# Filler matmuls in the idle stretches of the TensorE tail for the last group

A Trainium2 kernel in raw Bass, reviewed for correctness before it was run.

## The reference

~~~python
import numpy as np
import jax
import jax.numpy as jnp
def _softmax(x, axis=-1):
    return jax.nn.softmax(x, axis=axis)
def _gelu(x):
    return jax.nn.gelu(x, approximate=True)
def _silu(x):
    return jax.nn.silu(x)
def _sigmoid(x):
    return jax.nn.sigmoid(x)
def _layernorm(x, axis=-1, eps=1e-05):
    m = jnp.mean(x, axis=axis, keepdims=True)
    v = jnp.var(x, axis=axis, keepdims=True)
    return (x - m) / jnp.sqrt(v + eps)
def _scatter_add(tgt, idx, src, axis=0):
    return tgt.at[idx].add(src)
def _segment_sum(src, seg, n):
    return jax.ops.segment_sum(src, seg, n)
kernel_name = 'mk_flamingo_gated_d1_seqx_r4_9c292c'
def setup_inputs(seed: int=0):
    np.random.seed(seed)
    _w = jnp.asarray
    def _rec_inputs():
        import jax
        import jax.numpy as jnp
        _rk = jax.random.key(seed)
        x = 7.22e-05 + 1 * jax.random.normal(jax.random.fold_in(_rk, 1), (16, 128, 256), jnp.float32)
        _lenS = 128 - jax.random.randint(jax.random.fold_in(_rk, 7), (16,), 0, max(1, 128 // 4) + 1, jnp.int32)
        _lenS2 = 128 - jax.random.randint(jax.random.fold_in(_rk, 8), (16,), 0, max(1, 128 // 4) + 1, jnp.int32)
        _ctx_1024P = jax.random.normal(jax.random.fold_in(_rk, 11), (16, 16, 256), jnp.float32)
        _ctx_1024c = jax.random.dirichlet(jax.random.fold_in(_rk, 511), 0.3 * jnp.ones((16,), jnp.float32), (16, 128))
        _ctx_1024t = jnp.einsum('bsk,bkd->bsd', _ctx_1024c, _ctx_1024P)
        _ctx_1024t = _ctx_1024t * jax.lax.rsqrt(jnp.mean(jnp.square(_ctx_1024t)) + 1e-12) * 0.953939
        ctx_1024 = -1.52775e-05 + 0.999936 * (_ctx_1024t + 0.3 * jax.random.normal(jax.random.fold_in(_rk, 611), (16, 128, 256), jnp.float32))
        _validS = jnp.arange(128)[None, :] < _lenS[:, None]
        _validS2 = jnp.arange(128)[None, :] < _lenS2[:, None]
        _causal = jnp.tril(jnp.ones((128, 128), dtype=bool))
        mask_BxS2_bk0 = jnp.logical_not(jnp.broadcast_to(_validS2[:, :], (16, 128)))
        _g = jax.random.normal(jax.random.fold_in(_rk, 9001), (2, 1), jnp.float32)
        _g = jnp.sign(_g) * jnp.maximum(jnp.abs(_g), 1.0) + (_g == 0) * 1.0
        g_xattn = _g[0]
        g_ffn = _g[1]
        return (x, ctx_1024, mask_BxS2_bk0, g_xattn, g_ffn)
    x, ctx_1024, mask_BxS2_bk0, g_xattn, g_ffn = _rec_inputs()
    def _L0_xattn_setup():
        import jax, jax.numpy as jnp
        import numpy as np
        D_MODEL = 256
        N_HEADS = 1
        HEAD_DIM = D_MODEL // N_HEADS
        N, LEN_Q, LEN_IN = (8, 256, 1024)
        key = jax.random.key(seed)
        ks = jax.random.split(key, 7)
        s = 1.0 / np.sqrt(D_MODEL)
        return {'query': jax.random.normal(ks[0], (N, LEN_Q, D_MODEL), dtype=jnp.float32), 'input_flatten': jax.random.normal(ks[1], (N, LEN_IN, D_MODEL), dtype=jnp.float32), 'input_padding_mask': jax.random.randint(ks[2], (N, LEN_IN), 0, 2).astype(bool), 'Wq': jax.random.normal(ks[3], (D_MODEL, D_MODEL), dtype=jnp.float32) * s, 'bq': jnp.zeros((D_MODEL,), dtype=jnp.float32), 'Wk': jax.random.normal(ks[4], (D_MODEL, D_MODEL), dtype=jnp.float32) * s, 'bk': jnp.zeros((D_MODEL,), dtype=jnp.float32), 'Wo': jax.random.normal(ks[5], (D_MODEL, D_MODEL), dtype=jnp.float32) * s, 'bo': jnp.zeros((D_MODEL,), dtype=jnp.float32)}
    _L0_xattn_all = _L0_xattn_setup()
    _L0_xattn_in = {k: v for k, v in _L0_xattn_all.items() if k in ('Wq', 'bq', 'Wk', 'bk', 'Wo', 'bo')}
    del _L0_xattn_all
    def _L0_ffn_setup():
        import jax, jax.numpy as jnp
        import numpy as np
        MAX_VAL = 100.0
        key = jax.random.key(seed)
        k1, k2, k3 = jax.random.split(key, 3)
        B, S, D_IN, D_OUT = (4, 2048, 256, 256)
        x = jax.random.normal(k1, (B, S, D_IN), dtype=jnp.float32)
        weights = jax.random.normal(k2, (D_OUT, D_IN), dtype=jnp.float32)
        scale = jnp.ones((D_OUT,), dtype=jnp.float32)
        bias = jax.random.normal(k3, (D_OUT,), dtype=jnp.float32)
        return {'x': x, 'weights': weights, 'scale': scale, 'bias': bias}
    _L0_ffn_all = _L0_ffn_setup()
    _L0_ffn_in = {k: v for k, v in _L0_ffn_all.items() if k in ('weights', 'scale', 'bias')}
    del _L0_ffn_all
    return {'x': x, 'ctx_1024': ctx_1024, 'mask_BxS2_bk0': mask_BxS2_bk0, 'g_xattn': g_xattn, 'g_ffn': g_ffn, 'L0_xattn_Wq': _L0_xattn_in['Wq'], 'L0_xattn_bq': _L0_xattn_in['bq'], 'L0_xattn_Wk': _L0_xattn_in['Wk'], 'L0_xattn_bk': _L0_xattn_in['bk'], 'L0_xattn_Wo': _L0_xattn_in['Wo'], 'L0_xattn_bo': _L0_xattn_in['bo'], 'L0_ffn_weights': _L0_ffn_in['weights'], 'L0_ffn_scale': _L0_ffn_in['scale'], 'L0_ffn_bias': _L0_ffn_in['bias']}
def reference(x, ctx_1024, mask_BxS2_bk0, g_xattn, g_ffn, L0_xattn_Wq, L0_xattn_bq, L0_xattn_Wk, L0_xattn_bk, L0_xattn_Wo, L0_xattn_bo, L0_ffn_weights, L0_ffn_scale, L0_ffn_bias):
    import jax
    import jax.numpy as jnp
    def _L0_xattn_ref(query, input_flatten, input_padding_mask, Wq, bq, Wk, bk, Wo, bo):
        import jax, jax.numpy as jnp
        import numpy as np
        D_MODEL = 256
        N_HEADS = 1
        HEAD_DIM = D_MODEL // N_HEADS
        N, LEN_Q, LEN_IN = (8, 256, 1024)
        n, len_q, _ = query.shape
        len_in = input_flatten.shape[1]
        Q = (query @ Wq.T + bq).reshape(n, len_q, N_HEADS, HEAD_DIM).transpose(0, 2, 1, 3)
        K = (input_flatten @ Wk.T + bk).reshape(n, len_in, N_HEADS, HEAD_DIM).transpose(0, 2, 1, 3)
        scores = jnp.einsum('nhqd,nhkd->nhqk', Q, K)
        scores = jnp.where(input_padding_mask[:, None, None, :], -jnp.inf, scores)
        attn = jax.nn.softmax(scores, axis=-1)
        V = jnp.broadcast_to(input_flatten[:, None], (n, N_HEADS, len_in, D_MODEL))
        out = jnp.einsum('nhql,nhld->nhqd', attn, V)
        out = out.transpose(0, 2, 1, 3).reshape(n, len_q, D_MODEL)
        return out @ Wo.T + bo
    def _L0_ffn_ref(x, weights, scale, bias):
        import jax, jax.numpy as jnp
        import numpy as np
        MAX_VAL = 100.0
        w = (weights >= 0.0).astype(x.dtype) * 2.0 - 1.0
        y = jnp.einsum('bsi,oi->bso', x, w)
        y = y * scale + bias
        y = jnp.clip(y, -MAX_VAL, MAX_VAL)
        return y
    x = x + jnp.tanh(g_xattn[0]) * _L0_xattn_ref(_layernorm(x, axis=-1), ctx_1024, mask_BxS2_bk0, L0_xattn_Wq, L0_xattn_bq, L0_xattn_Wk, L0_xattn_bk, L0_xattn_Wo, L0_xattn_bo)
    x = x + jnp.tanh(g_ffn[0]) * _L0_ffn_ref(_layernorm(x, axis=-1), L0_ffn_weights, L0_ffn_scale, L0_ffn_bias)
    return x
_drawn_inputs = setup_inputs
def setup_inputs(seed=0):
    import zlib
    import numpy as np
    out = dict(_drawn_inputs(seed))
    spreads = {'L0_xattn_bq': (0.0, 0.1),
     'L0_xattn_bk': (0.0, 0.1),
     'L0_xattn_bo': (0.0, 0.1),
     'L0_ffn_scale': (1.0, 0.2)}
    factors = {}
    for name, (base, spread) in spreads.items():
        noise = np.random.default_rng([zlib.crc32(name.encode()), seed]).standard_normal(out[name].shape)
        drawn = base * np.exp(spread * noise) if base else spread * noise
        out[name] = jnp.asarray(drawn.astype(out[name].dtype))
    for name, factor in factors.items():
        out[name] = (out[name] * factor).astype(out[name].dtype)
    return out
~~~

## The kernel before

This version passed the check below.

~~~python
from contextlib import ExitStack
import concourse.bass as bass
from concourse import mybir
ALU = mybir.AluOpType
ACT = mybir.ActivationFunctionType
AX = mybir.AxisListType
F32 = mybir.dt.float32
F32R = mybir.dt.float32r
U8 = mybir.dt.uint8
P = 128
WARM_UP = 18
EPS = 1e-5
CLIP = 100.0
MASKED = 3.0e38
CEILING = 1.5e38
def gated_xattn_ffn(nc, x, ctx, mask, g_xattn, g_ffn, wq, bq, wk, bk, wo, bo, w_ffn, scale_ffn, bias_ffn, out):
    B, S, D = x.shape
    assert S == P and ctx.shape[1] == P
    DC = D // P
    GB = 2
    G = B // GB
    T = GB * P
    L = G - 1
    x_rows = x.rearrange("b s d -> s b d")
    ctx_rows = ctx.rearrange("b s d -> s b d")
    out_rows = out.rearrange("b s d -> s b d")
    with ExitStack() as stack:
        def sb(name, shape, dt=F32):
            return stack.enter_context(nc.sbuf_tensor(name, shape, dt))
        def sem(name):
            return stack.enter_context(nc.semaphore(name))
        def bank(name):
            return stack.enter_context(nc.psum_tensor(name, [P, 512], F32))
        xT_bank, cT_bank, k_bank, z_bank = bank("ps_xT"), bank("ps_cT"), bank("ps_K"), bank("ps_Z")
        s_banks, o_bank, f_bank = [bank("ps_S0"), bank("ps_S1")], bank("ps_O"), bank("ps_F")
        by_chunk = lambda b: b[:, :].rearrange("p (c t) -> p c t", c=DC)
        by_row = lambda b: b[:, :].rearrange("p (b d) -> p b d", b=GB)
        ps_xT, ps_cT, ps_K = by_chunk(xT_bank), by_chunk(cT_bank), by_chunk(k_bank)
        ps_Z, ps_O, ps_F = by_row(z_bank), by_row(o_bank), by_row(f_bank)
        ps_wT = by_chunk(f_bank)
        last_O, last_F = [ps_O[:, 0], k_bank[:, 0:D]], [ps_F[:, 0], z_bank[:, 0:D]]
        last_x1T = [ps_xT[:, :, 0:P], ps_cT[:, :, P:2 * P]]
        ps_S = [s[:, 0:P] for s in s_banks]
        ps_PT = [s[:, P:2 * P] for s in s_banks]
        x_sb, ctx_sb = sb("x_sb", [P, B, D]), sb("ctx_sb", [P, B, D])
        xb_sb, x1_sb, out_sb = sb("xb_sb", [P, B, D]), sb("x1_sb", [P, B, D]), sb("out_sb", [P, B, D])
        xn = sb("xn", [P, B, D])
        mask_u8, mask_add = sb("mask_u8", [P, B, P], U8), sb("mask_add", [P, B, P])
        bn_x, bn_1 = sb("bn_x", [P, B, 6]), sb("bn_1", [P, B, 6])
        mv_x, mv_1 = sb("mv_x", [P, B, 2]), sb("mv_1", [P, B, 2])
        ve_x, ve_1 = sb("ve_x", [P, B]), sb("ve_1", [P, B])
        mr_x, nmr_x = sb("mr_x", [P, B]), sb("nmr_x", [P, B])
        rstd_x, rstd_1 = sb("rstd_x", [P, B]), sb("rstd_1", [P, B])
        smin, psum_p, recip_p = sb("smin", [P, B]), sb("psum_p", [P, B]), sb("recip_p", [P, B])
        xT = sb("xT", [P, 2, DC, T])
        cT_hi, cT_lo = sb("cT_hi", [P, 2, DC, T], F32R), sb("cT_lo", [P, 2, DC, T], F32R)
        K_sb = sb("K_sb", [P, 2, DC, T])
        Z_sb = sb("Z_sb", [P, 2, GB, D])
        t_sb, p_sb, PT_sb = sb("t_sb", [P, 2, GB, P]), sb("p_sb", [P, 2, GB, P]), sb("PT_sb", [P, 2, GB, P])
        x1T_hi, x1T_lo = sb("x1T_hi", [P, 2, DC, T], F32R), sb("x1T_lo", [P, 2, DC, T], F32R)
        y_scaled, y_biased, y_clip = (sb(n, [P, 2, GB, D]) for n in ("y_scaled", "y_biased", "y_clip"))
        wq_sb, wk_sb, wo_sb = sb("wq_sb", [P, DC, D]), sb("wk_sb", [P, DC, D]), sb("wo_sb", [P, DC, D])
        wq_neg = sb("wq_neg", [P, DC, D])
        w_sb, w_sign2, w_mid = sb("w_sb", [P, DC, D]), sb("w_sign2", [P, DC, D]), sb("w_mid", [P, DC, D])
        wqk_hi, wqk_lo = sb("wqk_hi", [P, DC, D], F32R), sb("wqk_lo", [P, DC, D], F32R)
        woT_hi, woT_lo = sb("woT_hi", [P, DC, D], F32R), sb("woT_lo", [P, DC, D], F32R)
        wT = sb("wT", [P, DC, D], F32R)
        wq_sum, wq_off, w_sum, w_mean = (sb(n, [P, DC]) for n in ("wq_sum", "wq_off", "w_sum", "w_mean"))
        vec_rows = sb("vec_rows", [2 * DC, P])
        bq_mean, bk_col, u_col = sb("bq_mean", [P, DC]), sb("bk_col", [P, DC]), sb("u_col", [P, DC])
        bo_sb, bo_g = sb("bo_sb", [P, D]), sb("bo_g", [P, D])
        scale_sb, scale_g = sb("scale_sb", [P, D]), sb("scale_g", [P, D])
        bias_sb, bias_g = sb("bias_sb", [P, 1, D]), sb("bias_g", [P, 1, D])
        gates, tanh_g = sb("gates", [P, 2]), sb("tanh_g", [P, 2])
        lim_pos, lim = sb("lim_pos", [P, 1]), sb("lim", [P, 2])
        ident, minus_half = sb("ident", [P, P]), sb("minus_half", [P, GB])
        ps_vec, ps_u = o_bank[:, 0:2 * DC], o_bank[:, 16:16 + DC]
        x_loaded, ctx_loaded = [sem(f"x_loaded{g}") for g in range(G)], [sem(f"ctx_loaded{g}") for g in range(G)]
        wq_loaded, wk_loaded, vecs_loaded, wo_loaded, w_loaded = (
            sem(n) for n in ("wq_loaded", "wk_loaded", "vecs_loaded", "wo_loaded", "w_loaded"))
        gates_loaded, bo_loaded, scale_loaded, bias_loaded, mask_loaded, stored = (
            sem(n) for n in ("gates_loaded", "bo_loaded", "scale_loaded", "bias_loaded", "mask_loaded", "stored"))
        zeroed, ident_ready, half_ready, mask_ready, tanh_ready = (
            sem(n) for n in ("zeroed", "ident_ready", "half_ready", "mask_ready", "tanh_ready"))
        bo_g_ready, affine_ready, lim_pos_ready, lim_ready = (
            sem(n) for n in ("bo_g_ready", "affine_ready", "lim_pos_ready", "lim_ready"))
        wq_sum_ready, ps_vec_ready, bq_ready, bk_ready, wq_off_ready, wq_neg_ready = (
            sem(n) for n in ("wq_sum_ready", "ps_vec_ready", "bq_ready", "bk_ready", "wq_off_ready", "wq_neg_ready"))
        ps_wqk_ready, wqk_hi_ready, wqk_lo_ready, ps_u_ready, u_ready = (
            sem(n) for n in ("ps_wqk_ready", "wqk_hi_ready", "wqk_lo_ready", "ps_u_ready", "u_ready"))
        ps_woT_ready, woT_hi_ready, woT_lo_ready = (sem(n) for n in ("ps_woT_ready", "woT_hi_ready", "woT_lo_ready"))
        sign2_ready, w_sum_ready, w_mean_ready, w_mid_ready, ps_wT_ready, wT_ready = (
            sem(n) for n in ("sign2_ready", "w_sum_ready", "w_mean_ready", "w_mid_ready", "ps_wT_ready", "wT_ready"))
        xT_prod, cT_prod, K_prod, Z_prod, S_prod, PT_prod, O_prod, x1T_prod, F_prod = (
            sem(n) for n in ("xT_prod", "cT_prod", "K_prod", "Z_prod", "S_prod", "PT_prod", "O_prod", "x1T_prod", "F_prod"))
        bn_x_done, mv_x_done, ve_x_done, rstd_x_done, mr_x_done, nmr_x_done, xn_done, xb_done = (
            sem(n) for n in ("bn_x_done", "mv_x_done", "ve_x_done", "rstd_x_done", "mr_x_done", "nmr_x_done", "xn_done",
                             "xb_done"))
        bn_1_done, mv_1_done, ve_1_done, rstd_1_done = (
            sem(n) for n in ("bn_1_done", "mv_1_done", "ve_1_done", "rstd_1_done"))
        xT_done, cT_hi_done, cT_lo_done, K_done, Z_done = (
            sem(n) for n in ("xT_done", "cT_hi_done", "cT_lo_done", "K_done", "Z_done"))
        t_done, p_done, PT_done, recip_done, x1_done = (
            sem(n) for n in ("t_done", "p_done", "PT_done", "recip_done", "x1_done"))
        x1T_hi_done, x1T_lo_done, scaled_done, biased_done, clip_done, out_done, pool_clip_done, pool_out_done = (
            sem(n) for n in ("x1T_hi_done", "x1T_lo_done", "scaled_done", "biased_done", "clip_done", "out_done",
                             "pool_clip_done", "pool_out_done"))
        rows = lambda g: slice(g * GB, (g + 1) * GB)
        block = stack.enter_context(nc.Block())
        @block.sync
        def _(sp):
            def load_x(g):
                sp.dma_start(x_sb[:, rows(g), :], x_rows[:, rows(g), :]).then_inc(x_loaded[g], 16)
            def load_ctx(g):
                sp.dma_start(ctx_sb[:, rows(g), :], ctx_rows[:, rows(g), :]).then_inc(ctx_loaded[g], 16)
            sp.dma_start(wq_sb[:], wq.rearrange("(c p) d -> p c d", p=P)).then_inc(wq_loaded, 16)
            load_ctx(0)
            load_x(0)
            load_x(1)
            load_ctx(1)
            sp.dma_start(mask_u8[:], mask.rearrange("(o b) k -> o b k", o=1).to_broadcast([P, B, P])
                         ).then_inc(mask_loaded, 16)
            sp.dma_start(w_sb[:], w_ffn.rearrange("(c p) d -> p c d", p=P)).then_inc(w_loaded, 16)
            sp.dma_start(bo_sb[:], bo.rearrange("(o d) -> o d", o=1).to_broadcast([P, D])).then_inc(bo_loaded, 16)
            sp.dma_start(scale_sb[:], scale_ffn.rearrange("(o d) -> o d", o=1).to_broadcast([P, D])
                         ).then_inc(scale_loaded, 16)
            sp.dma_start(bias_sb[:, 0, :], bias_ffn.rearrange("(o d) -> o d", o=1).to_broadcast([P, D])
                         ).then_inc(bias_loaded, 16)
            for g in range(2, G):
                load_x(g)
                load_ctx(g)
            for g in range(L - 1):
                sp.wait_ge(out_done, g + 1)
                sp.dma_start(out_rows[:, rows(g), :], out_sb[:, rows(g), :]).then_inc(stored, 16)
            sp.wait_ge(pool_out_done, GB)
            sp.dma_start(out_rows[:, rows(L - 1), :], out_sb[:, rows(L - 1), :]).then_inc(stored, 16)
            for b in range(GB):
                sp.wait_ge(out_done, L - 1 + b + 1)
                sp.dma_start(out_rows[:, L * GB + b, :], out_sb[:, L * GB + b, :]).then_inc(stored, 16)
            sp.wait_ge(stored, 16 * (G + 1))
        @block.scalar
        def _(act):
            act.dma_start(wk_sb[:], wk.rearrange("(c p) d -> p c d", p=P)).then_inc(wk_loaded, 16)
            for k, v in enumerate((bq, bk)):
                act.dma_start(vec_rows[k * DC:(k + 1) * DC, :], v.rearrange("(c p) -> c p", p=P)).then_inc(vecs_loaded, 16)
            act.dma_start(wo_sb[:], wo.rearrange("(c p) d -> p c d", p=P)).then_inc(wo_loaded, 16)
            def evict_cT_hi(g):
                act.wait_ge(cT_prod, g + 1)
                nc.scalar.copy(cT_hi[:, g % 2], ps_cT).then_inc(cT_hi_done, 1)
            def normalise_x(g):
                act.wait_ge(nmr_x_done, g + 1)
                for b in range(GB):
                    r = g * GB + b
                    nc.scalar.activation(xn[:, r], x_sb[:, r], ACT.Identity, scale=rstd_x[:, r:r + 1],
                                         bias=nmr_x[:, r:r + 1]).then_inc(xn_done, 1)
            def evict_xT(g):
                act.wait_ge(xT_prod, g + 1)
                nc.scalar.copy(xT[:, g % 2], ps_xT).then_inc(xT_done, 1)
            def evict_K(g):
                act.wait_ge(K_prod, g + 1)
                for m in range(DC):
                    nc.scalar.activation(K_sb[:, g % 2, m], ps_K[:, m], ACT.Identity, bias=u_col[:, m:m + 1]
                                         ).then_inc(K_done, 1)
            def evict_Z(g):
                act.wait_ge(Z_prod, g + 1)
                nc.scalar.copy(Z_sb[:, g % 2], ps_Z).then_inc(Z_done, 1)
            def exp(g):
                for b in range(GB):
                    r = g * GB + b
                    act.wait_ge(t_done, r + 1)
                    nc.scalar.activation(p_sb[:, g % 2, b], t_sb[:, g % 2, b], ACT.Exp, scale=-1.0,
                                         bias=smin[:, r:r + 1], accum_out=psum_p[:, r:r + 1]).then_inc(p_done, 1)
            def evict_PT(g):
                for b in range(GB):
                    act.wait_ge(PT_prod, GB * g + b + 1)
                    nc.scalar.copy(PT_sb[:, g % 2, b], ps_PT[b]).then_inc(PT_done, 1)
            def evict_x1T_hi(g):
                act.wait_ge(x1T_prod, g + 1)
                nc.scalar.copy(x1T_hi[:, g % 2], ps_xT).then_inc(x1T_hi_done, 1)
            def evict_last_x1T_hi(b):
                act.wait_ge(x1T_prod, L + b + 1)
                nc.scalar.copy(x1T_hi[:, L % 2, :, b * P:(b + 1) * P], last_x1T[b]).then_inc(x1T_hi_done, 1)
            evict_cT_hi(0)
            act.wait_ge(gates_loaded, 32)
            nc.scalar.activation(tanh_g[:], gates[:], ACT.Tanh).then_inc(tanh_ready, 1)
            act.wait_ge(ps_wqk_ready, 1)
            nc.scalar.copy(wqk_hi[:], ps_K).then_inc(wqk_hi_ready, 1)
            act.wait_ge(ps_woT_ready, 1)
            act.wait_ge(tanh_ready, 1)
            nc.scalar.activation(woT_hi[:], by_chunk(z_bank), ACT.Identity, scale=tanh_g[:, 0:1]).then_inc(woT_hi_ready, 1)
            normalise_x(0)
            act.wait_ge(u_ready, 1)
            evict_K(0)
            evict_xT(0)
            evict_Z(0)
            for i in range(G + 1):
                if 1 <= i < G:
                    evict_K(i)
                if 1 <= i < G:
                    evict_x1T_hi(i - 1)
                elif i == G:
                    for b in range(GB):
                        evict_last_x1T_hi(b)
                if i + 1 < G:
                    normalise_x(i + 1)
                if 1 <= i < G:
                    evict_Z(i)
                if i < G:
                    exp(i)
                if i + 1 < G:
                    evict_cT_hi(i + 1)
                if i == 0:
                    act.wait_ge(ps_wT_ready, 1)
                    nc.scalar.copy(wT[:], ps_wT).then_inc(wT_ready, 1)
                if i < G:
                    evict_PT(i)
                if i + 1 < G:
                    evict_xT(i + 1)
        @block.gpsimd
        def _(pool):
            nc.gpsimd.memset(ident[:], 0.0).then_inc(zeroed, 1)
            nc.gpsimd.memset(minus_half[:], -0.5).then_inc(half_ready, 1)
            pool.wait_ge(zeroed, 1)
            nc.gpsimd.affine_select(out=ident[:], in_=ident[:], compare_op=ALU.not_equal, fill=1.0, base=0,
                                    pattern=[[-1, P]], channel_multiplier=1).then_inc(ident_ready, 1)
            for k, v in enumerate((g_xattn, g_ffn)):
                pool.dma_start(gates[:, k:k + 1], v.rearrange("(o d) -> o d", o=1).to_broadcast([P, 1])
                               ).then_inc(gates_loaded, 16)
            def norm_of_x(g):
                pool.wait_ge(mv_x_done, GB * (g + 1))
                nc.gpsimd.tensor_scalar(ve_x[:, rows(g)], mv_x[:, rows(g), 1], EPS, None, ALU.add).then_inc(ve_x_done, 1)
                pool.wait_ge(ve_x_done, g + 1)
                nc.gpsimd.tensor_tensor(rstd_x[:, rows(g)], ve_x[:, rows(g)], minus_half[:], ALU.pow).then_inc(rstd_x_done, 1)
                pool.wait_ge(rstd_x_done, g + 1)
                nc.gpsimd.tensor_tensor(mr_x[:, rows(g)], mv_x[:, rows(g), 0], rstd_x[:, rows(g)], ALU.mult).then_inc(mr_x_done, 1)
                pool.wait_ge(mr_x_done, g + 1)
                nc.gpsimd.tensor_scalar(nmr_x[:, rows(g)], mr_x[:, rows(g)], -1.0, 1.0, ALU.mult, ALU.add
                                        ).then_inc(nmr_x_done, 1)
            def rstd_of_x1(g):
                pool.wait_ge(mv_1_done, GB * (g + 1))
                nc.gpsimd.tensor_scalar(ve_1[:, rows(g)], mv_1[:, rows(g), 1], EPS, None, ALU.add).then_inc(ve_1_done, 1)
                pool.wait_ge(ve_1_done, g + 1)
                nc.gpsimd.tensor_tensor(rstd_1[:, rows(g)], ve_1[:, rows(g)], minus_half[:], ALU.pow).then_inc(rstd_1_done, 1)
            def rstd_of_last_x1(b):
                r = L * GB + b
                pool.wait_ge(mv_1_done, r + 1)
                nc.gpsimd.tensor_scalar(ve_1[:, r:r + 1], mv_1[:, r:r + 1, 1], EPS, None, ALU.add).then_inc(ve_1_done, 1)
                pool.wait_ge(ve_1_done, L + b + 1)
                nc.gpsimd.tensor_tensor(rstd_1[:, r:r + 1], ve_1[:, r:r + 1], minus_half[:, 0:1], ALU.pow
                                        ).then_inc(rstd_1_done, 1)
            def clip_and_add(g):
                for b in range(GB):
                    pool.wait_ge(biased_done, GB * g + b + 1)
                    nc.gpsimd.tensor_scalar(y_clip[:, g % 2, b], y_biased[:, g % 2, b], lim[:, 0:1], lim[:, 1:2],
                                            ALU.min, ALU.max).then_inc(pool_clip_done, 1)
                for b in range(GB):
                    pool.wait_ge(pool_clip_done, b + 1)
                    nc.gpsimd.tensor_tensor(out_sb[:, GB * g + b], y_clip[:, g % 2, b], x1_sb[:, GB * g + b], ALU.add
                                            ).then_inc(pool_out_done, 1)
            def mask_terms(g):
                nc.gpsimd.tensor_scalar(mask_add[:, rows(g)], mask_u8[:, rows(g)], MASKED, 1.0, ALU.mult, ALU.mult
                                        ).then_inc(mask_ready, 1)
            def add_bo(g):
                for b in range(GB):
                    r = g * GB + b
                    nc.gpsimd.tensor_tensor(xb_sb[:, r], x_sb[:, r], bo_g[:], ALU.add).then_inc(xb_done, 1)
            def add_bias(g):
                for b in range(GB):
                    pool.wait_ge(scaled_done, GB * g + b + 1)
                    nc.gpsimd.tensor_tensor(y_biased[:, g % 2, b], y_scaled[:, g % 2, b], bias_g[:, 0], ALU.add
                                            ).then_inc(biased_done, 1)
            pool.wait_ge(half_ready, 1)
            norm_of_x(0)
            pool.wait_ge(mask_loaded, 16)
            mask_terms(0)
            norm_of_x(1)
            pool.wait_ge(tanh_ready, 1)
            pool.wait_ge(bo_loaded, 16)
            nc.gpsimd.tensor_scalar(bo_g[:], bo_sb[:], tanh_g[:, 0:1], 1.0, ALU.mult, ALU.mult).then_inc(bo_g_ready, 1)
            pool.wait_ge(bo_g_ready, 1)
            add_bo(0)
            pool.wait_ge(scale_loaded, 16)
            nc.gpsimd.tensor_scalar(scale_g[:], scale_sb[:], tanh_g[:, 1:2], 1.0, ALU.mult, ALU.mult
                                    ).then_inc(affine_ready, 1)
            pool.wait_ge(bias_loaded, 16)
            nc.gpsimd.tensor_scalar(bias_g[:, 0], bias_sb[:, 0], tanh_g[:, 1:2], 1.0, ALU.mult, ALU.mult
                                    ).then_inc(affine_ready, 1)
            nc.gpsimd.tensor_scalar(lim_pos[:], tanh_g[:, 1:2], CLIP, 1.0, ALU.mult, ALU.mult).then_inc(lim_pos_ready, 1)
            pool.wait_ge(lim_pos_ready, 1)
            nc.gpsimd.tensor_scalar(lim[:, 0:1], tanh_g[:, 1:2], -CLIP, lim_pos[:], ALU.mult, ALU.max).then_inc(lim_ready, 1)
            nc.gpsimd.tensor_scalar(lim[:, 1:2], tanh_g[:, 1:2], -CLIP, lim_pos[:], ALU.mult, ALU.min).then_inc(lim_ready, 1)
            pool.wait_ge(affine_ready, 2)
            for i in range(G + 1):
                if i >= 2:
                    add_bias(i - 2)
                if 1 <= i < G:
                    rstd_of_x1(i - 1)
                elif i == G:
                    for b in range(GB):
                        rstd_of_last_x1(b)
                    pool.wait_ge(lim_ready, 2)
                    clip_and_add(L - 1)
                if i + 1 < G:
                    mask_terms(i + 1)
                    add_bo(i + 1)
                if i + 2 < G:
                    norm_of_x(i + 2)
        @block.vector
        def _(dve):
            def stats_x(g):
                dve.wait_ge(x_loaded[g], 16)
                for b in range(GB):
                    nc.vector.bn_stats(bn_x[:, g * GB + b], x_sb[:, g * GB + b]).then_inc(bn_x_done, 1)
                for b in range(GB):
                    dve.wait_ge(bn_x_done, GB * g + b + 1)
                    nc.vector.bn_aggr(mv_x[:, g * GB + b], bn_x[:, g * GB + b]).then_inc(mv_x_done, 1)
            def stats_x1(g):
                for b in range(GB):
                    dve.wait_ge(x1_done, GB * g + b + 1)
                    nc.vector.bn_stats(bn_1[:, g * GB + b], x1_sb[:, g * GB + b]).then_inc(bn_1_done, 1)
                for b in range(GB):
                    dve.wait_ge(bn_1_done, GB * g + b + 1)
                    nc.vector.bn_aggr(mv_1[:, g * GB + b], bn_1[:, g * GB + b]).then_inc(mv_1_done, 1)
            def split_cT(g):
                dve.wait_ge(cT_hi_done, g + 1)
                nc.vector.tensor_tensor(cT_lo[:, g % 2], ps_cT, cT_hi[:, g % 2].bitcast(F32), ALU.subtract
                                        ).then_inc(cT_lo_done, 1)
            def split_x1T(g):
                dve.wait_ge(x1T_hi_done, g + 1)
                nc.vector.tensor_tensor(x1T_lo[:, g % 2], ps_xT, x1T_hi[:, g % 2].bitcast(F32), ALU.subtract
                                        ).then_inc(x1T_lo_done, 1)
            def mask_and_min(g):
                dve.wait_ge(mask_ready, g + 1)
                for b in range(GB):
                    r = g * GB + b
                    dve.wait_ge(S_prod, r + 1)
                    nc.vector.tensor_tensor_reduce(t_sb[:, g % 2, b], ps_S[b], mask_add[:, r], 1.0, CEILING,
                                                   ALU.add, ALU.min, smin[:, r:r + 1]).then_inc(t_done, 1)
            def residual(g):
                dve.wait_ge(p_done, GB * (g + 1))
                nc.vector.reciprocal(recip_p[:, rows(g)], psum_p[:, rows(g)]).then_inc(recip_done, 1)
                dve.wait_ge(recip_done, g + 1)
                dve.wait_ge(xb_done, GB * (g + 1))
                dve.wait_ge(O_prod, g + 1)
                for b in range(GB):
                    r = g * GB + b
                    nc.vector.scalar_tensor_tensor(out=x1_sb[:, r], in0=ps_O[:, b], scalar=recip_p[:, r:r + 1],
                                                   in1=xb_sb[:, r], op0=ALU.mult, op1=ALU.add).then_inc(x1_done, 1)
            def last_x1(b):
                r = L * GB + b
                dve.wait_ge(p_done, r + 1)
                nc.vector.reciprocal(recip_p[:, r:r + 1], psum_p[:, r:r + 1]).then_inc(recip_done, 1)
                dve.wait_ge(recip_done, L + b + 1)
                dve.wait_ge(xb_done, r + 1)
                dve.wait_ge(O_prod, L + b + 1)
                nc.vector.scalar_tensor_tensor(out=x1_sb[:, r], in0=last_O[b], scalar=recip_p[:, r:r + 1],
                                               in1=xb_sb[:, r], op0=ALU.mult, op1=ALU.add).then_inc(x1_done, 1)
                dve.wait_ge(x1_done, r + 1)
                nc.vector.bn_stats(bn_1[:, r], x1_sb[:, r]).then_inc(bn_1_done, 1)
                dve.wait_ge(bn_1_done, r + 1)
                nc.vector.bn_aggr(mv_1[:, r], bn_1[:, r]).then_inc(mv_1_done, 1)
            def split_last_x1T(b):
                dve.wait_ge(x1T_hi_done, L + b + 1)
                t = slice(b * P, (b + 1) * P)
                nc.vector.tensor_tensor(x1T_lo[:, L % 2, :, t], last_x1T[b], x1T_hi[:, L % 2, :, t].bitcast(F32),
                                        ALU.subtract).then_inc(x1T_lo_done, 1)
            def last_y(b):
                r = L * GB + b
                dve.wait_ge(rstd_1_done, L + b + 1)
                dve.wait_ge(F_prod, L + b + 1)
                nc.vector.scalar_tensor_tensor(out=y_scaled[:, L % 2, b], in0=last_F[b], scalar=rstd_1[:, r:r + 1],
                                               in1=scale_g[:], op0=ALU.mult, op1=ALU.mult).then_inc(scaled_done, 1)
                dve.wait_ge(scaled_done, r + 1)
                nc.vector.tensor_tensor(y_biased[:, L % 2, b], y_scaled[:, L % 2, b], bias_g[:, 0], ALU.add
                                        ).then_inc(biased_done, 1)
                dve.wait_ge(biased_done, r + 1)
                nc.vector.tensor_scalar(y_clip[:, L % 2, b], y_biased[:, L % 2, b], lim[:, 0:1], lim[:, 1:2],
                                        ALU.min, ALU.max).then_inc(clip_done, 1)
                dve.wait_ge(clip_done, L - 1 + b + 1)
                nc.vector.tensor_tensor(out_sb[:, r], y_clip[:, L % 2, b], x1_sb[:, r], ALU.add).then_inc(out_done, 1)
            def scale_y(g):
                if g == 0:
                    dve.wait_ge(affine_ready, 1)
                dve.wait_ge(rstd_1_done, g + 1)
                dve.wait_ge(F_prod, g + 1)
                for b in range(GB):
                    r = g * GB + b
                    nc.vector.scalar_tensor_tensor(out=y_scaled[:, g % 2, b], in0=ps_F[:, b], scalar=rstd_1[:, r:r + 1],
                                                   in1=scale_g[:], op0=ALU.mult, op1=ALU.mult).then_inc(scaled_done, 1)
            def clip_and_add(g):
                if g == 0:
                    dve.wait_ge(lim_ready, 2)
                dve.wait_ge(biased_done, GB * (g + 1))
                nc.vector.tensor_scalar(y_clip[:, g % 2], y_biased[:, g % 2], lim[:, 0:1], lim[:, 1:2], ALU.min, ALU.max
                                        ).then_inc(clip_done, 1)
                dve.wait_ge(clip_done, g + 1)
                nc.vector.tensor_tensor(out_sb[:, rows(g)], y_clip[:, g % 2], x1_sb[:, rows(g)], ALU.add
                                        ).then_inc(out_done, 1)
            dve.wait_ge(wq_loaded, 16)
            nc.vector.tensor_reduce(wq_sum[:], wq_sb[:], AX.X, ALU.add).then_inc(wq_sum_ready, 1)
            dve.wait_ge(ps_vec_ready, 1)
            nc.vector.tensor_scalar(bq_mean[:], ps_vec[:, 0:DC], 1.0 / D, None, ALU.mult).then_inc(bq_ready, 1)
            nc.vector.tensor_copy(bk_col[:], ps_vec[:, DC:2 * DC]).then_inc(bk_ready, 1)
            dve.wait_ge(bq_ready, 1)
            dve.wait_ge(wq_sum_ready, 1)
            nc.vector.scalar_tensor_tensor(out=wq_off[:], in0=wq_sum[:], scalar=1.0 / D, in1=bq_mean[:],
                                           op0=ALU.mult, op1=ALU.subtract).then_inc(wq_off_ready, 1)
            dve.wait_ge(wq_off_ready, 1)
            for c in range(DC):
                nc.vector.tensor_scalar(wq_neg[:, c], wq_sb[:, c], -1.0, wq_off[:, c:c + 1], ALU.mult, ALU.add
                                        ).then_inc(wq_neg_ready, 1)
            split_cT(0)
            stats_x(0)
            dve.wait_ge(wqk_hi_ready, 1)
            nc.vector.tensor_tensor(wqk_lo[:], ps_K, wqk_hi[:].bitcast(F32), ALU.subtract).then_inc(wqk_lo_ready, 1)
            dve.wait_ge(woT_hi_ready, 1)
            nc.vector.scalar_tensor_tensor(out=woT_lo[:], in0=by_chunk(z_bank), scalar=tanh_g[:, 0:1],
                                           in1=woT_hi[:].bitcast(F32), op0=ALU.mult, op1=ALU.subtract
                                           ).then_inc(woT_lo_ready, 1)
            dve.wait_ge(ps_u_ready, 1)
            nc.vector.tensor_copy(u_col[:], ps_u).then_inc(u_ready, 1)
            stats_x(1)
            dve.wait_ge(w_loaded, 16)
            nc.vector.tensor_scalar(w_sign2[:], w_sb[:], 0.0, 2.0, ALU.is_ge, ALU.mult).then_inc(sign2_ready, 1)
            dve.wait_ge(sign2_ready, 1)
            nc.vector.tensor_reduce(w_sum[:], w_sign2[:], AX.X, ALU.add).then_inc(w_sum_ready, 1)
            dve.wait_ge(w_sum_ready, 1)
            nc.vector.tensor_scalar(w_mean[:], w_sum[:], 1.0 / D, None, ALU.mult).then_inc(w_mean_ready, 1)
            dve.wait_ge(w_mean_ready, 1)
            for c in range(DC):
                nc.vector.tensor_scalar(w_mid[:, c], w_sign2[:, c], w_mean[:, c:c + 1], None, ALU.subtract
                                        ).then_inc(w_mid_ready, 1)
            for i in range(G):
                if i >= 1:
                    residual(i - 1)
                    stats_x1(i - 1)
                if i + 2 < G:
                    stats_x(i + 2)
                if i >= 1:
                    split_x1T(i - 1)
                if i < G:
                    mask_and_min(i)
                if i >= 2:
                    clip_and_add(i - 2)
                if i + 1 < G:
                    split_cT(i + 1)
                if i >= 1:
                    scale_y(i - 1)
            for b in range(GB):
                last_x1(b)
            for b in range(GB):
                split_last_x1T(b)
            for b in range(GB):
                last_y(b)
        @block.tensor
        def _(pe):
            def transposes(dst, src):
                for b in range(GB):
                    for c in range(DC):
                        last = nc.tensor.transpose(dst[:, c, b * P:(b + 1) * P], src[:, b, c * P:(c + 1) * P], ident[:])
                return last
            def accumulate(dst, pairs):
                for n, (lhsT, rhs) in enumerate(pairs):
                    last = nc.tensor.matmul(dst, lhsT, rhs, start=(n == 0), stop=(n == len(pairs) - 1))
                return last
            def transpose_x(g):
                pe.wait_ge(xn_done, GB * (g + 1))
                if g >= 2:
                    pe.wait_ge(x1T_lo_done, g - 1)
                elif g == 1:
                    pe.wait_ge(xT_done, 1)
                transposes(ps_xT, xn[:, rows(g)]).then_inc(xT_prod, 1)
            def transpose_ctx(g):
                pe.wait_ge(ctx_loaded[g], 16)
                if g >= 1:
                    pe.wait_ge(cT_lo_done, g)
                transposes(ps_cT, ctx_sb[:, rows(g)]).then_inc(cT_prod, 1)
            def transpose_x1(g):
                pe.wait_ge(x1_done, GB * (g + 1))
                pe.wait_ge(xT_done, min(g + 2, G))
                transposes(ps_xT, x1_sb[:, rows(g)]).then_inc(x1T_prod, 1)
            def project_K(g):
                pe.wait_ge(cT_lo_done, g + 1)
                if g >= 1:
                    pe.wait_ge(K_done, DC * g)
                else:
                    pe.wait_ge(wqk_lo_ready, 1)
                for m in range(DC):
                    pairs = []
                    for c in range(DC):
                        w_hi, w_lo = (w[:, c, m * P:(m + 1) * P] for w in (wqk_hi, wqk_lo))
                        pairs += [(w_hi, cT_hi[:, g % 2, c]), (w_hi, cT_lo[:, g % 2, c]), (w_lo, cT_hi[:, g % 2, c])]
                    last = accumulate(ps_K[:, m], pairs)
                last.then_inc(K_prod, 1)
            def project_Z(g, batches=range(GB)):
                pe.wait_ge(cT_lo_done, g + 1)
                if g >= 1:
                    pe.wait_ge(Z_done, g)
                else:
                    pe.wait_ge(woT_lo_ready, 1)
                for b in batches:
                    pairs = []
                    for c in range(DC):
                        c_hi, c_lo = (t[:, g % 2, c, b * P:(b + 1) * P] for t in (cT_hi, cT_lo))
                        pairs += [(c_hi, woT_hi[:, c]), (c_hi, woT_lo[:, c]), (c_lo, woT_hi[:, c])]
                    last = accumulate(ps_Z[:, b], pairs)
                if GB - 1 in batches:
                    last.then_inc(Z_prod, 1)
            def scores(g):
                pe.wait_ge(xT_done, g + 1)
                pe.wait_ge(K_done, DC * (g + 1))
                for b in range(GB):
                    if g >= 1:
                        pe.wait_ge(PT_done, GB * (g - 1) + b + 1)
                    accumulate(ps_S[b], [(xT[:, g % 2, c, b * P:(b + 1) * P], K_sb[:, g % 2, c, b * P:(b + 1) * P])
                                         for c in range(DC)]).then_inc(S_prod, 1)
            def transpose_p(g):
                for b in range(GB):
                    pe.wait_ge(p_done, GB * g + b + 1)
                    nc.tensor.transpose(ps_PT[b], p_sb[:, g % 2, b], ident[:]).then_inc(PT_prod, 1)
            def attend(g):
                pe.wait_ge(Z_done, g + 1)
                if g >= 1:
                    pe.wait_ge(x1_done, GB * g)
                for b in range(GB):
                    pe.wait_ge(PT_done, GB * g + b + 1)
                    last = nc.tensor.matmul(ps_O[:, b], PT_sb[:, g % 2, b], Z_sb[:, g % 2, b], start=True, stop=True)
                last.then_inc(O_prod, 1)
            def ffn(g):
                pe.wait_ge(x1T_lo_done, g + 1)
                if g >= 1:
                    pe.wait_ge(scaled_done, GB * g)
                else:
                    pe.wait_ge(wT_ready, 1)
                for b in range(GB):
                    pairs = []
                    for c in range(DC):
                        pairs += [(t[:, g % 2, c, b * P:(b + 1) * P], wT[:, c]) for t in (x1T_hi, x1T_lo)]
                    last = accumulate(ps_F[:, b], pairs)
                last.then_inc(F_prod, 1)
            def finish_last():
                for b in range(GB):
                    pe.wait_ge(p_done, GB * L + b + 1)
                    nc.tensor.transpose(ps_PT[b], p_sb[:, L % 2, b], ident[:]).then_inc(PT_prod, 1)
                pe.wait_ge(Z_done, G)
                pe.wait_ge(x1_done, GB * L)
                for b in range(GB):
                    pe.wait_ge(PT_done, GB * L + b + 1)
                    nc.tensor.matmul(last_O[b], PT_sb[:, L % 2, b], Z_sb[:, L % 2, b], start=True, stop=True
                                     ).then_inc(O_prod, 1)
                for b in range(GB):
                    pe.wait_ge(x1_done, GB * L + b + 1)
                    if b == 0:
                        pe.wait_ge(x1T_lo_done, L)
                    for c in range(DC):
                        last = nc.tensor.transpose(last_x1T[b][:, c], x1_sb[:, GB * L + b, c * P:(c + 1) * P], ident[:])
                    last.then_inc(x1T_prod, 1)
                pe.wait_ge(scaled_done, GB * L)
                for b in range(GB):
                    pe.wait_ge(x1T_lo_done, L + b + 1)
                    pairs = []
                    for c in range(DC):
                        pairs += [(t[:, L % 2, c, b * P:(b + 1) * P], wT[:, c]) for t in (x1T_hi, x1T_lo)]
                    accumulate(last_F[b], pairs).then_inc(F_prod, 1)
            pe.wait_ge(ident_ready, 1)
            for _ in range(WARM_UP):
                nc.tensor.transpose(f_bank[:, 0:P], ident[:], ident[:])
            pe.wait_ge(vecs_loaded, 32)
            nc.tensor.transpose(ps_vec, vec_rows[:], ident[0:2 * DC, 0:2 * DC]).then_inc(ps_vec_ready, 1)
            transpose_ctx(0)
            pe.wait_ge(wk_loaded, 16)
            pe.wait_ge(wq_neg_ready, DC)
            for m in range(DC):
                last = accumulate(ps_K[:, m], [(wk_sb[:, e, m * P:(m + 1) * P], wq_neg[:, e]) for e in range(DC)])
            last.then_inc(ps_wqk_ready, 1)
            pe.wait_ge(wo_loaded, 16)
            transposes(by_chunk(z_bank), wo_sb).then_inc(ps_woT_ready, 1)
            pe.wait_ge(bk_ready, 1)
            for m in range(DC):
                last = accumulate(ps_u[:, m:m + 1], [(wq_neg[:, e, m * P:(m + 1) * P], bk_col[:, e:e + 1])
                                                     for e in range(DC)])
            last.then_inc(ps_u_ready, 1)
            project_K(0)
            transpose_x(0)
            project_Z(0)
            for i in range(L):
                if i >= 1:
                    project_K(i)
                if i >= 1:
                    transpose_x1(i - 1)
                if i >= 1:
                    project_Z(i)
                if i < G:
                    scores(i)
                if i + 1 < G:
                    transpose_ctx(i + 1)
                if i >= 1:
                    ffn(i - 1)
                else:
                    pe.wait_ge(w_mid_ready, DC)
                    transposes(ps_wT, w_mid).then_inc(ps_wT_ready, 1)
                if i < G:
                    transpose_p(i)
                if i + 1 < G:
                    transpose_x(i + 1)
                if i < G:
                    attend(i)
            project_K(L)
            transpose_x1(L - 1)
            project_Z(L, [0])
            scores(L)
            project_Z(L, [1])
            ffn(L - 1)
            finish_last()
_INS = ['x', 'ctx_1024', 'mask_BxS2_bk0', 'g_xattn', 'g_ffn', 'L0_xattn_Wq', 'L0_xattn_bq', 'L0_xattn_Wk', 'L0_xattn_bk',
        'L0_xattn_Wo', 'L0_xattn_bo', 'L0_ffn_weights', 'L0_ffn_scale', 'L0_ffn_bias']
_OUTS = [((16, 128, 256), 'float32')]
def kernel(**inputs):
    import numpy as _np
    import concourse.bacc as _bacc
    from concourse import mybir as _mybir
    from concourse.bass_utils import run_bass_kernel_spmd as _run
    nc = _bacc.Bacc("TRN2", target_bir_lowering=False, num_devices=1)
    arrays, args = {}, []
    for name in _INS:
        a = _np.ascontiguousarray(inputs[name])
        arrays[f"in_{name}_dram"] = a
        args.append(nc.dram_tensor(f"in_{name}_dram", a.shape, _mybir.dt.from_np(a.dtype), kind="ExternalInput").ap())
    for i, (shape, dtype) in enumerate(_OUTS):
        dt = _mybir.dt.from_np(_np.dtype(dtype))
        args.append(nc.dram_tensor(f"out_{i}_dram", shape, dt, kind="ExternalOutput").ap())
    gated_xattn_ffn(nc, *args)
    r = _run(nc, [arrays], core_ids=[0])
    got = tuple(r.results[0][f"out_{i}_dram"] for i in range(len(_OUTS)))
    return got[0]
~~~

## The change

The tail for the last group is a serial chain between TensorE, ScalarE and VectorE, so TensorE sits idle while it waits for the exponentials, the residual and the split of x1. The change adds a helper `fill` that issues identity-by-identity matmuls into PSUM regions that the next real instruction overwrites. It calls the helper before each long wait in `finish_last`, so the array keeps working and its clock does not drop. The wait on `x1_done` moves below one of the fills so that those matmuls run during the wait.

~~~diff
--- before.py
+++ after.py
@@ -537,26 +537,33 @@
                     for c in range(DC):
                         pairs += [(t[:, g % 2, c, b * P:(b + 1) * P], wT[:, c]) for t in (x1T_hi, x1T_lo)]
                     last = accumulate(ps_F[:, b], pairs)
                 last.then_inc(F_prod, 1)
+            def fill(dst, n):
+                for _ in range(n):
+                    nc.tensor.matmul(dst, ident[:], ident[:], start=True, stop=True)
             def finish_last():
+                fill(ps_PT[0], 2)
                 for b in range(GB):
                     pe.wait_ge(p_done, GB * L + b + 1)
                     nc.tensor.transpose(ps_PT[b], p_sb[:, L % 2, b], ident[:]).then_inc(PT_prod, 1)
                 pe.wait_ge(Z_done, G)
                 pe.wait_ge(x1_done, GB * L)
+                fill(last_O[0][:, 0:P], 1)
                 for b in range(GB):
                     pe.wait_ge(PT_done, GB * L + b + 1)
                     nc.tensor.matmul(last_O[b], PT_sb[:, L % 2, b], Z_sb[:, L % 2, b], start=True, stop=True
                                      ).then_inc(O_prod, 1)
                 for b in range(GB):
-                    pe.wait_ge(x1_done, GB * L + b + 1)
                     if b == 0:
                         pe.wait_ge(x1T_lo_done, L)
+                        fill(last_x1T[0][:, 0], 2)
+                    pe.wait_ge(x1_done, GB * L + b + 1)
                     for c in range(DC):
                         last = nc.tensor.transpose(last_x1T[b][:, c], x1_sb[:, GB * L + b, c * P:(c + 1) * P], ident[:])
                     last.then_inc(x1T_prod, 1)
                 pe.wait_ge(scaled_done, GB * L)
+                fill(last_F[0][:, 0:P], 3)
                 for b in range(GB):
                     pe.wait_ge(x1T_lo_done, L + b + 1)
                     pairs = []
                     for c in range(DC):
~~~

## The check

The check is the build for the chip, then a run in the instruction-level simulator with its race detector on. The run must end, and the outputs must be finite and agree with the reference within bounds. The ways it can end:

A. it passes
B. a data race: two accesses to the same memory (SBUF, PSUM or DRAM) that nothing orders, a PSUM bank conflict among them
C. a semaphore race: a wait that different increments can meet, or an increment or clear that is not ordered with a wait and can change what the wait sees
D. deadlock or hang: instructions wait on each other for ever, whether the build finds the cycle, the simulator stops, or the run times out
E. NaN or inf turns up in an output or on the way
F. wrong values: finite, but they differ from the reference by more than the check allows
G. a read of memory that was never written or still holds another tile's data, or an access out of bounds
H. the build refuses the kernel: no space, an operand or instruction that the hardware rules do not allow, or a check of the builder such as low-precision accumulation
I. the chip stops the program with an error

## The review, before the run

No semaphore count changes, because the fills carry no `then_inc`. Each fill must still be free to write its PSUM bank where it is issued. The PSUM page of the Trainium skill says TensorE and VectorE must not touch one bank and quadrant together, even at disjoint columns. Ordering is therefore judged per bank. G = 8, GB = 2, L = 7.

**`fill(last_O[0][:, 0:P], 1)`, bank ps_O.** Its last reader is `residual(6)` on VectorE, which brings `x1_done` to 14. The fill follows `pe.wait_ge(x1_done, GB * L)`, which is 14. Safe.

**`fill(last_x1T[0][:, 0], 2)`, bank ps_xT.** ScalarE reads it in `evict_x1T_hi(6)`, and VectorE then reads it in `split_x1T(6)`, which waits for `x1T_hi_done` and raises `x1T_lo_done` to 7. The fill follows `pe.wait_ge(x1T_lo_done, L)`. Moving the `x1_done` wait below it is harmless, because the fill reads only `ident` and the transposes still wait. Safe.

**`fill(last_F[0][:, 0:P], 3)`, bank ps_F.** `scale_y(6)` is the last reader and brings `scaled_done` to 14. The fill follows `pe.wait_ge(scaled_done, GB * L)`. Safe.

**`fill(ps_PT[0], 2)`, bank ps_S0.** This one stands before any wait in `finish_last`. `ps_PT[0]` is columns 128:256 of `s_banks[0]`, and `ps_S[0]` is columns 0:128 of the same bank.
- The earlier reader of the PT columns is `evict_PT(6)`. `scores(7)` waited for `PT_done` 13 before writing S0, so those bytes are free.
- `scores(7)` leaves S in this bank. VectorE reads it in `mask_and_min(7)` through `tensor_tensor_reduce(t_sb[...], ps_S[b], ...)`, which gives `t_done` 15.
- The old code reached the bank again only after `pe.wait_ge(p_done, GB * L + b + 1)`. ScalarE's `exp` waits on `t_done`, so that wait covered the VectorE read. The fill now precedes it.

The waits between `scores(7)` and the fill do not replace it.
- `project_Z(L, [1])` waits for `cT_lo_done` 8 and `Z_done` 7, both older than the S read.
- `ffn(L - 1)` waits for `x1T_lo_done` 7 and `scaled_done` 12.
- In VectorE's trip i = 7 the order is `residual(6)`, `stats_x1(6)`, `split_x1T(6)`, `mask_and_min(7)`, `clip_and_add(5)`, `scale_y(6)`. `x1T_lo_done` 7 is raised just before `mask_and_min(7)`, and `scaled_done` 12 is from the trip before.

No semaphore raised after the S0 read is awaited before the fill. TensorE's write and VectorE's read of bank ps_S0 are unordered. The second scores group, `project_Z` for one batch and 8 FFN matmuls separate them in time and probably let VectorE finish first, but nothing enforces that.

Elsewhere the kernel serialises engines by bank: `last_O`, `last_x1T` and `last_F` each put their two batches in different banks. That leaves this fill as the exception.

**Values.** The fill touches none of S's bytes. `start=True` clears written-bits, not data, and S's accumulation is finished. Each fill region is overwritten by a later `start=True` matmul or transpose in TensorE program order, as the warm-up already does. Even with the race, finite and correct values are likely in simulation.

**Operands.** Each destination is a [128, 128] fp32 region inside one bank. `ident` is fp32 and complete after `ident_ready`. The build should accept it.

**Deadlock and semaphores.** No wait is added. One moves below two instructions that depend on nothing pending. No cycle arises.

Least trust: `fill(ps_PT[0], 2)`. What remains uncertain is whether the detector judges disjoint columns of one bank by ordering or only by overlap in simulated time.

Chances: A 0.22, B 0.71, C 0.01, D 0.01, E 0.01, F 0.01, G 0.01, H 0.01, I 0.01.

Forecast: B.

## The result

The version failed with a data race.

~~~text
PsumBankConflict: PSUM bank conflict (core 0): PE WRITE(ps_S0) and the earlier DVE READ(ps_S0) both use PSUM bank 4, partitions 0-31, and nothing orders them: the earlier instruction is DVE instruction #161 and engine PE is only synchronized with DVE instructions through #160. Two engines may not access one 2048-byte PSUM bank within the same 32-partition quadrant at the same time, reads included and whether or not their bytes overlap (here partitions 0-127 on DVE and 0-127 on PE): the bank is one single-ported RAM per partition and the hardware does not arbitrate. On trn2 the NEFF runs to completion and NRT reports TRAINIUM_NC_ERROR_TYPE_PSUM_COLLISION (NRT_EXEC_COMPLETED_WITH_ERR, code 1004), a colliding read can return corrupted data and a colliding Activation or DVE write is mostly dropped; measured for every pairing of a PE write, an Activation read or write and a DVE read or write in one block, clean across quadrants and across banks. Order the two with a semaphore wait, or put them on different banks. (neuron-cc's scheduler fences such pairs, in a pass concourse does not run; Tile serializes the accesses to each PSUM bank.)
Prior Instruction I-775 : DVE TENSOR_TENSOR_REDUCE_ADD_MIN wait:S[S_prod]>=15 out=[dt.float32@t_sb_set+256:[[512, 128], [1, 128]], dt.float32@smin_set+14:[[16, 128], [1, 1]]] in=[dt.float32@ps_S0_set:[[512, 128], [1, 128]], dt.float32@mask_add_set+1792:[[2048, 128], [1, 128]], 150000000000000000000000000000000000000, 1] isa_opcode=174 verify=True op_name=TENSOR_TENSOR_REDUCE_ADD_MIN rd1_en=True subdim=0 shape=CustomDveShape.TTSS imm2=0.0 row=1 perf_max=0 stateful=False 
Current Instruction I-1435 :  PE Matmult out=[dt.float32@ps_S0_set+128:[[512, 128], [1, 128]]] in=[dt.float32@ident_set:[[128, 128], [1, 128]], dt.float32@ident_set:[[128, 128], [1, 128]]] start_tensor_calc=True stop_tensor_calc=True tile_size=(128, 128) tile_position=(0, 0) 
~~~

## The repair

A later version passed the same check. Against the failing version:

~~~diff
--- before.py
+++ after.py
@@ -542,7 +542,7 @@
                 for _ in range(n):
                     nc.tensor.matmul(dst, ident[:], ident[:], start=True, stop=True)
             def finish_last():
-                fill(ps_PT[0], 2)
+                fill(last_O[1][:, 0:P], 2)
                 for b in range(GB):
                     pe.wait_ge(p_done, GB * L + b + 1)
                     nc.tensor.transpose(ps_PT[b], p_sb[:, L % 2, b], ident[:]).then_inc(PT_prod, 1)
@@ -597,21 +597,16 @@
                     transpose_x1(i - 1)
                 if i >= 1:
                     project_Z(i)
-                if i < G:
-                    scores(i)
-                if i + 1 < G:
-                    transpose_ctx(i + 1)
+                scores(i)
+                transpose_ctx(i + 1)
                 if i >= 1:
                     ffn(i - 1)
                 else:
                     pe.wait_ge(w_mid_ready, DC)
                     transposes(ps_wT, w_mid).then_inc(ps_wT_ready, 1)
-                if i < G:
-                    transpose_p(i)
-                if i + 1 < G:
-                    transpose_x(i + 1)
-                if i < G:
-                    attend(i)
+                transpose_p(i)
+                transpose_x(i + 1)
+                attend(i)
             project_K(L)
             transpose_x1(L - 1)
             project_Z(L, [0])
~~~

## Which parts matter

Each of these was run through the same check:

- only the part of the repair at lines 545 to 545 (from `fill(ps_PT[0], 2)`) of the failing version: passed the check
- only the part of the repair at lines 600 to 603 (from `if i < G:`) of the failing version: failed with a data race, as before
- only the part of the repair at lines 609 to 614 (from `if i < G:`) of the failing version: failed with a data race, as before

## Why

The fault is one call, `fill(ps_PT[0], 2)`, at the head of `finish_last`. `ps_PT[0]` is columns 128 to 255 of `s_banks[0]`, and `ps_S[0]` is columns 0 to 127 of the same tensor, so both lie in the bank of ps_S0.

`scores(7)` leaves the scores of row r = GB*L + 0 = 14 in that bank. VectorE reads them in `mask_and_min(7)`. The tool's prior instruction is that read: it waits for `S_prod` to reach 15, which is r + 1. Its `mask_add` offset of 1792 is 14 * 128, and its `smin` offset is 14. The current instruction is a TensorE matmul of `ident` by `ident` into ps_S0 at offset 128, which is the fill.

Before the change, TensorE next touched this bank after `pe.wait_ge(p_done, GB * L + b + 1)`, which is 15 for b = 0. ScalarE raises that count only after `act.wait_ge(t_done, r + 1)`, and `t_done` 15 comes from the VectorE read. The old order was thus read, `t_done`, `exp`, `p_done`, write. The fill stands before that wait and loses the whole chain.

The waits TensorE makes between `scores(7)` and the fill do not replace it. `project_Z(L, [1])` needs `cT_lo_done` 8 and `Z_done` 7. `ffn(L - 1)` needs `x1T_lo_done` 7 and `scaled_done` 12. The newest VectorE instruction among these is the one in `split_x1T(6)`, which stands directly before the read in VectorE's code. This agrees with "engine PE is only synchronized with DVE instructions through #160" when the read is #161.

The repair line `fill(last_O[1][:, 0:P], 2)` moves the fill to `k_bank`. The last reader there is ScalarE's `evict_K(7)`, which brings `K_done` to 16. `scores(7)` has already waited for `DC * (g + 1)`, also 16. The later matmul into `last_O[1]` overwrites the filler with `start=True`. The order is real, so this cures the conflict rather than hiding it. Run alone, this line passed.

The other two parts delete `i < G` and `i + 1 < G` tests inside `for i in range(L)`. There i is at most 6 and G is 8, so the tests always hold and the emitted instructions are the same. Each of these parts alone failed with a data race, as before.

The evidence does not settle whether the two accesses would overlap in time. The second scores group, one batch of `project_Z` and eight FFN matmuls lie between the first scores group and the fill. Nor does it show whether the fills keep the TensorE clock up. Waiting for `t_done` 15 before the original fill would also supply the order (not run).

## On a chip

It can do harm if the two accesses overlap: the PSUM page of the Trainium skill reports status 1004 and mostly wrong data for a read that collides with a TensorE write in one bank and quadrant, even at disjoint columns. Here that could corrupt the scores of row 14 as VectorE reads them. Whether they would overlap on a chip is not shown, since nothing in the code forces or prevents it.

## The review in hindsight

The review was right on both the letter and the place. The deciding step was to judge each fill by bank rather than by bytes, and then to list every wait between `scores(7)` and the fill. Its sentence "No semaphore raised after the S0 read is awaited before the fill" is what the tool reports. Its remark that `x1T_lo_done` 7 is raised just before `mask_and_min(7)` agrees with the tool's last synchronized instruction, #160.

It held back 0.22 for a pass because it was unsure whether the detector judges disjoint columns of one bank by order or only by overlap in simulated time. The message answers that: "nothing orders them", and the rule holds "whether or not their bytes overlap". The three fills it cleared are unchanged in the run with line 545 alone, which passed.

## What to carry to other kernels

When a write is added ahead of an existing wait, find what that wait protected. A wait for data, such as the one on `p_done` here, may also be the only thing that orders an earlier read of the same PSUM bank.

Judge filler matmuls by the whole bank they land in, not just by the columns they write. Check that the bank's last reader is already covered by a wait earlier in TensorE's own program, as `K_done` covers `k_bank` here. Check also that the columns hold nothing still to be read and that no accumulation group is open in the bank, since `start=True` clears its written-bits.
